# A change to a kernel

A Trainium2 kernel in Tile. Each change is traced through the code before it is run; then its result is given, and at the end why.

## The inputs

From the reference program:

~~~python
kernel_name = 'mk_decoder_preln_d1_seqx_r4_f31d9e'
~~~

The reference program's inputs, by name, type and shape:

~~~text
x: float32 [16, 128, 1024]
ctx_4096: float32 [16, 128, 1024]
L0_attn_Wqkv: float32 [1024, 768]
L0_attn_bqkv: float32 [768]
L0_attn_Wo: float32 [256, 1024]
L0_attn_bo: float32 [1024]
L0_xattn_Wq: float32 [512, 128]
L0_xattn_Wk: float32 [512, 128]
L0_xattn_Wv: float32 [512, 128]
L0_xattn_Wo: float32 [128, 512]
L0_xattn_bo: float32 [128]
L0_xattn_g: float32 [1, 128, 1]
L0_ffn_gate_Wq: int32 [2752, 512]
L0_ffn_up_Wq: int32 [2752, 512]
L0_ffn_down_Wq: int32 [1024, 1376]
L0_ffn_gate_scale: float32 [2752, 16]
L0_ffn_gate_zero: float32 [2752, 16]
L0_ffn_up_scale: float32 [2752, 16]
L0_ffn_up_zero: float32 [2752, 16]
L0_ffn_down_scale: float32 [1024, 43]
L0_ffn_down_zero: float32 [1024, 43]
~~~

## The kernel

This version passes the check below. Parts that the changes do not touch are left out, as marked.

~~~python
import math
from collections import deque
from contextlib import ExitStack
import concourse.bass as bass
import concourse.tile as tile
from concourse import mybir
from concourse.bass import ds, ts
from concourse.masks import make_identity
from concourse._compat import with_exitstack
F32 = mybir.dt.float32
I32 = mybir.dt.int32
AF = mybir.ActivationFunctionType
ALU = mybir.AluOpType
AX = mybir.AxisListType
PSUM = bass.MemoryType.PSUM
P = 128
B, S, C = 16, 128, 1024
DH = C // 4
HEADS, DIM_HEAD = 8, 64
HIDDEN = HEADS * DIM_HEAD
INTER = 2752
GROUP = 64
EPS = 1e-5
CC = C // P
NB = C // P
TB = 512
BPT = TB // S
NT = B // BPT
# ... lines 29 to 34 stand in the diff
RB = len(BLOCKS) - 1
RW = BLOCKS[RB][1]
REST = 2 * RW - P
SUBS = [(start + s * w, w) for start, w in BLOCKS[:RB] for s in range(2)]
SUBS += [(BLOCKS[RB][0], P), (BLOCKS[RB][0] + P, REST)]
class InOrder:
    def __init__(self, tc, engine):
        self._tc, self._engine = tc, engine
    def __getattr__(self, name):
        fn = getattr(self._engine, name)
        return lambda *args, **kw: self._tc.keep_in_program_order(fn(*args, **kw))
@with_exitstack
def decoder_layer(
    ctx: ExitStack,
    tc: tile.TileContext,
    x: bass.AP,
    cx: bass.AP,
    cxt: bass.AP,
    wqkv: bass.AP,
    bqk: bass.AP,
    bv: bass.AP,
    wo: bass.AP,
    bo: bass.AP,
    xwq: bass.AP,
    xwk: bass.AP,
    xwv: bass.AP,
    xwo: bass.AP,
    xbo: bass.AP,
    xg: bass.AP,
    gq: bass.AP,
    gsz: bass.AP,
    uq: bass.AP,
    usz: bass.AP,
# ... lines 68 to 74 stand in the diff
    small = ctx.enter_context(tc.tile_pool(name="small", bufs=4))
    soon = ExitStack()
    xres = soon.enter_context(tc.tile_pool(name="xres", bufs=1, reuse_waits="tile"))
    ident = const.tile([P, P], F32, name="ident")
    make_identity(nc, ident)
    X = []
    def residual_tiles(pool, batches):
        for b in batches[::2]:
            t = pool.tile([P, 2, C], F32, name=f"X{b}", tag=f"X{b}")
            X.extend((t[:, 0], t[:, 1]))
    residual_tiles(xres, range(HB))
    late = ExitStack()
    xlate = late.enter_context(tc.tile_pool(name="xlate", bufs=1, side="right", reuse_waits="tile"))
    residual_tiles(xlate, range(HB, B))
    mv = stat.tile([P, B, 2], F32, name="mv")
    rstd = stat.tile([P, B], F32, name="rstd")
    mhalf = const.tile([P, BPT], F32, name="mhalf")
    nc.vector.memset(mhalf, -0.5)
    def row_stats(b, vector=nc.vector):
        st = small.tile([P, 2, 6], F32, name="bnst")
        for h in range(2):
            vector.bn_stats(st[:, h, :], X[b][:, ts(h, 512)])
        vector.bn_aggr(mv[:, b, :], st)
    def row_rstd(b0, n, vector=nc.vector):
        r = rstd[:, ds(b0, n)]
        vector.tensor_scalar(r, mv[:, ds(b0, n), 1], EPS, None, ALU.add)
        nc.gpsimd.tensor_tensor(r, r, mhalf[:, :n], ALU.pow)
    def normalise(dst, src, b):
        nc.vector.tensor_scalar(
            dst, src, mv[:, b, 0:1], rstd[:, b : b + 1], ALU.subtract, ALU.mult
        )
    shift = stat.tile([P, B], F32, name="shift")
    def row_shift(b, vector):
        vector.scalar_tensor_tensor(
            shift[:, b : b + 1], mv[:, b, 0:1], -1.0, rstd[:, b : b + 1], ALU.mult, ALU.mult
        )
    def normalise_act(dst, src, b):
        nc.scalar.activation(
            dst, src, AF.Identity, bias=shift[:, b : b + 1], scale=rstd[:, b : b + 1]
        )
    pools = {}
    def prep_pools(stack, name, c, ahead):
        for key, bufs in (("a", 3), ("c", c), ("raw", ahead + 1), ("sz", ahead + 1)):
            pools[key] = stack.enter_context(
                tc.tile_pool(name=f"{name}_{key}", bufs=bufs, side="right", reuse_waits="tile")
            )
    dram = ctx.enter_context(tc.tile_pool(name="wdram", bufs=1, space=bass.MemoryType.DRAM))
    wprep = {}
    def load_raw(blk, mat, s):
        start, w = BLOCKS[blk]
        raw = pools["raw"].tile([P, 512], I32, name="raw")
        if mat == "d":
            raw, sz = raw[:w], pools["sz"].tile([P, 2, 512], F32, name="szd")[:w]
            nc.sync.dma_start(raw, dq[ds(start // 2, w), ts(s, 512)])
            for g in range(w // 32):
                row = dsz[start // GROUP + g, ts(s, 1024)].rearrange("(t f) -> t f", t=2)
                nc.sync.dma_start(sz[ts(g, 32)], row.partition_broadcast(32))
            return raw, *(sz[:, t].unsqueeze(1).to_broadcast([w, 2, 512]) for t in range(2))
        matrices = {"g": (gq, gsz), "u": (uq, usz)}
        sz = pools["sz"].tile([P, 2, P], F32, name="sz")
        raw = raw.rearrange("p (j f) -> p j f", j=JC)
        if mat == "r":
            parts = [(m, *SUBS[-1]) for m in "gu"]
        elif mat == "m":
# ... lines 139 to 141 left out
        at = 0
        for m, off, w in parts:
            q, szs = matrices[m]
            nc.sync.dma_start(raw[:, :, ds(at, w)], q[:, :, ds(off, w)])
            nc.sync.dma_start(
                sz[:, :, ds(at, w)], szs[:, ds(2 * off, 2 * w)].rearrange("p (t f) -> p t f", t=2)
            )
            at += w
        scale, zero = (sz[:, t].unsqueeze(1).to_broadcast([P, 2 * JC, P]) for t in range(2))
        return raw, scale, zero
    def prepare(jobs, ahead, queue, vector=nc.vector):
        units = [(blk, mat, s) for blk, mat in jobs for s in range(1 if mat == "r" else 2)]
        loads = deque(load_raw(*u) for u in units[:ahead])
# ... lines 155 to 158 left out
        for k, (blk, mat, s) in enumerate(units):
# ... lines 160 to 164 left out
            if k + ahead < len(units):
                loads.append(load_raw(*units[k + ahead]))
            pair = pools["a"].tile([P, 2, 512], F32, name="pa")[: size[0]]
# ... lines 168 to 172 left out
            ):
                A[(n, s) if mat == "d" else (s, n)] = pair[:, n]
                nib = pair[:, n].bitcast(I32)
                vector.tensor_scalar(
                    nib if mat == "d" else nib.rearrange("p (j f) -> p j f", j=JC), raw, *ops
                )
            if mat != "d":
                pair = pair.rearrange("p n (j f) -> p (n j) f", f=P)
            vector.tensor_tensor(pair, pair.bitcast(I32), zero, ALU.subtract)
            vector.tensor_tensor(pair, pair, scale, ALU.mult)
            yield
            if mat == "r":
                out = wprep[blk, mat] = dram.tile([2, *size], F32, name="wr0", tag="wr0")
                for n in range(2):
                    stores.append((out[n], A[0, n]))
# ... lines 188 to 190 left out
            out = wprep[blk, mat] = dram.tile(
                [7, *size], F32, name=f"w{mat}{blk}", tag=f"w{mat}{blk}"
            )
            def store(q, t):
                stores.append((out[(DOWN if mat == "d" else GATE).index(q)], t))
# ... lines 196 to 224 left out
        ps = psum.tile([P, 512], F32, name="mm")
# ... lines 226 to 243 left out
    ag = give_pool.enter_context(tc.tile_pool(name="a_g", bufs=1, reuse_waits="tile"))
    with (
        tc.tile_pool(name="a_w", bufs=1) as aw,
        tc.tile_pool(name="a_1", bufs=1) as a1,
        tc.tile_pool(name="a_2", bufs=2) as a2,
        tc.tile_pool(name="a_ps", bufs=5, space=PSUM) as aps,
        tc.tile_pool(name="a_tr", bufs=3, space=PSUM) as atr,
    ):
# ... lines 252 to 268 left out
        def turn_half(xn, xnT, b, h):
            tr = atr.tile([P, 4, P], F32, name="tr")
# ... lines 271 to 273 left out
        def turn(b, xnT):
            xn = a2.tile([P, C], F32, name="xn")
            normalise(xn, X[b], b)
            nc.vector.tensor_copy(*turn_half(xn, xnT, b, 0))
            nc.scalar.copy(*turn_half(xn, xnT, b, 1))
        def first_rows(xnT):
# ... lines 280 to 284 left out
            def rows(b):
                xn = a2.tile([P, C], F32, name="xn")
                row_shift(b, vector)
                normalise_act(xn, X[b], b)
                halves[b] = turn_half(xn, xnT, b, 0)
                nc.scalar.copy(*turn_half(xn, xnT, b, 1))
            def copy(b):
                vector.tensor_copy(*halves[b])
# ... lines 293 to 309 left out
        def query_key(f, xnT, qkT, ps=None, tokens=slice(None)):
            if ps is None:
                ps = aps.tile([P, TB], F32, name="mm")
# ... lines 313 to 324 left out
            ps = aps.tile([P, DH], F32, name="mm")
# ... lines 326 to 334 left out
        def weigh(qkT):
            scale = 1.0 / math.sqrt(DH)
            ps = aps.tile([P, BPT, S], F32, name="mm")
            for i in range(BPT):
                for d in range(2):
                    nc.tensor.matmul(
                        ps[:, i, :],
                        qkT[:, d, ts(i, S)],
                        qkT[:, 2 + d, ts(i, S)],
# ... lines 344 to 346 left out
            nmax = small.tile([P, BPT], F32, name="nmax")
            nc.vector.tensor_reduce(nmax, ps, AX.X, ALU.max, negate=True)
            nc.vector.tensor_scalar(nmax, nmax, scale, None, ALU.mult)
            at = a1.tile([P, BPT, S], F32, name="at")
            den = small.tile([P, BPT], F32, name="den")
            for i in range(BPT):
                nc.scalar.activation(
                    at[:, i, :],
                    ps[:, i, :],
                    AF.Exp,
                    bias=nmax[:, i : i + 1],
                    scale=scale,
                    accum_out=den[:, i : i + 1],
                )
            nc.vector.reciprocal(den, den)
            nc.vector.tensor_tensor(
                at, at, den.unsqueeze(2).to_broadcast([P, BPT, S]), ALU.mult
            )
            return at
        def turn_weights(at):
            tr = atr.tile([P, BPT, S], F32, name="tr")
            for i in range(BPT):
                nc.tensor.transpose(tr[:, i, :], at[:, i, :], ident)
            atT = a1.tile([P, BPT, S], F32, name="atT")
            nc.vector.tensor_copy(atT, tr)
            return atT
        def attend(atT, v):
            oT = ag.tile([P, 2, TB], F32, name="oT")
            for d in range(2):
                ps = aps.tile([P, BPT, S], F32, name="mm")
                for i in range(BPT):
                    nc.tensor.matmul(
                        ps[:, i, :], v[:, i, ts(d, P)], atT[:, i, :], start=True, stop=True
                    )
                nc.scalar.copy(oT[:, d, :], ps.rearrange("p i s -> p (i s)"))
# ... lines 382 to 388 left out
        for t in range(NT):
            xnT = xnTs.pop()
            more = t + 1 < NT
            if more:
                xnTs.append(a2.tile([P, CC, TB], F32, name="xnT"))
# ... lines 394 to 398 left out
            if t == 0:
                for f in range(4):
                    halves[f] = aps.tile([P, TB], F32, name="mm")
                    query_key(f, xnT, qkT, halves[f], ts(0, TB // 2))
            for f in range(4):
                if t == 0:
                    query_key(f, xnT, qkT, halves[f], ts(1, TB // 2))
# ... lines 406 to 408 left out
                if more:
                    if oT is not None:
                        give((t - 1) * BPT + f, oT)
                    turn((t + 1) * BPT + f, xnTs[0])
# ... lines 413 to 439 left out
    PASSES = (HB, 0)
    xt_all = [
        dram.tile([HB, 4, 4, Q, 2, JC, Q], F32, name=f"xt{p}", tag=f"xt{p}") for p in range(2)
    ]
    x_all = dram.tile([B, P, C], F32, name="x_all", tag="x_all")
    blocks = {}
    TOKENS = TB // Q
    def block_loads(p, blocks):
        for n, half in ((0, 0), (1, 0), (1, 1), (0, 1)):
            for i in range(2):
                src = xt_all[p][ds(half * BPT + 2 * i, 2), :, :, :, n]
                tc.keep_in_program_order(
                    nc.sync.dma_start(
                        blocks[n, half][:, ts(i, TOKENS // 2)],
                        src.rearrange("b a c i j t -> (c i) (b a) j t"),
                    )
                )
                yield
    def new_blocks(pool, tag):
        return {
            (n, half): pool.tile([P, TOKENS, JC, Q], F32, name=f"b{n}{half}", tag=tag(2 * n + half))
            for n in range(2)
# ... lines 462 to 468 stand in the diff
        xt = xt_all[PASSES.index(b - b % HB)][b % HB]
        for a in range(4):
            nc.sync.dma_start(
                xt[a].rearrange("c i n j t -> i c (n j t)"),
                kt[ts(a, Q)].rearrange("i c m t -> i c (m t)"),
            )
    units, sides = ExitStack(), ExitStack()
    def unit_pool(name, bufs, **kw):
        return units.enter_context(tc.tile_pool(name=name, bufs=bufs, reuse_waits="tile", **kw))
    def side_pool(name, bufs, **kw):
        return sides.enter_context(
            tc.tile_pool(name=name, bufs=bufs, side="right", reuse_waits="tile", **kw)
        )
# ... lines 482 to 498 stand in the diff
    def tick():
        for p in pend:
            p[0] -= 1
        due = [p for p in pend if p[0] <= 0]
        for p in due:
            pend.remove(p)
        for p in due:
            p[1]()
    if True:
        wq_sb = bw.tile([P, HIDDEN], F32, name="wq_sb")
        wk_sb = bw.tile([P, HIDDEN], F32, name="wk_sb")
        wvo = b0.tile([P, 2, 4, S], F32, name="wvo", tag="xn2")
        wv_sb, xwo_sb = wvo[:, 0], wvo[:, 1]
        g_sb = bs.tile([P, HEADS, S], F32, name="g_sb")
        xbo_sb = bs.tile([P, 1], F32, name="xbo_sb")
        gs_sb = bs.tile([P, 1], F32, name="gs_sb")
        ones = bs.tile([P, P], F32, name="ones")
        nc.sync.dma_start(wk_sb, xwk)
        nc.sync.dma_start(wq_sb, xwq)
        nc.sync.dma_start(wv_sb, xwv.rearrange("(r p) s -> p r s", p=P))
        nc.sync.dma_start(xwo_sb, xwo.rearrange("(r p) o -> p r o", p=P))
        nc.sync.dma_start(xbo_sb, xbo)
# ... lines 521 to 526 stand in the diff
            for e in range(2):
                ps = bps.tile([P, 4, S], F32, name="mm")
                for r in range(4):
                    tensor.matmul(
                        ps[:, r, :],
                        wv_sb[ts(e, D), r, :],
                        xwo_sb[ts(e, D), r, :],
                        start=True,
                        stop=True,
                    )
                dst = g_sb.rearrange("p (r e) o -> p e r o", e=2)[:, e]
                nc.scalar.mul(dst, ps, D**-0.5)
        def load_ctx(b):
            c = bcx.tile([P, C], F32, name="cx")
            nc.sync.dma_start(c, cx[b])
# ... lines 542 to 574 stand in the diff
            for i in range(2):
                tensor.matmul(
# ... lines 577 to 643 stand in the diff
                rows = X[b].rearrange("p (g j e n) -> p n j g e", g=16, j=JC, n=2)[:, n]
# ... lines 645 to 657 stand in the diff
                    out["y"] = b1.tile([P, C], F32, name="y")
                    out["sq"] = b1.tile([P, C], F32, name="sq")
                if part == 0:
                    bank[h] = bps.tile([P, 512], F32, name="mm")
                ps, y, sq = bank[h], out["y"], out["sq"]
# ... lines 663 to 670 stand in the diff
                if part == 0:
                    return
                nc.scalar.activation(y[:, ts(h, 512)], ps, AF.Identity, bias=xbo_sb)
                nc.scalar.activation(sq[:, ts(h, 512)], ps, AF.Square, bias=xbo_sb)
            def norms():
                y, sq = out["y"], out["sq"]
                for h in range(2):
                    ps = bps.tile([P, 512], F32, name="mm")
                    tensor.matmul(ps, ones, sq[:, ts(h, 512)], start=True, stop=True)
                    nc.scalar.activation(sq[:, ts(h, 512)], ps, AF.Ln)
                nc.scalar.activation(sq, sq, AF.Exp, scale=-0.5)
                steps = (scale, add, stats, lambda: row_shift(b, vector), lambda: turned(b))
                for n, step in enumerate(steps):
                    later(when[5] + n * when[6], step)
            def scale():
                y, sq = out["y"], out["sq"]
                vector.scalar_tensor_tensor(y, sq, 1e12, y, ALU.min, ALU.mult)
            def add():
                vector.scalar_tensor_tensor(X[b], out["y"], gs_sb, X[b], ALU.mult, ALU.add)
            def stats():
                row_stats(b, vector)
                row_rstd(b, 1, vector)
            for k in range(4):
                later(when[k], lambda k=k: piece(*divmod(k, 2)))
            later(when[4], norms)
        def rows(b):
            xn = b0.tile([P, C], F32, name="xn2", tag="xn2")
            row_shift(b, vector)
            normalise_act(xn, X[b], b)
            return xn
        T0 = {}
        def operand(q):
            b12 = blocks[0, 1]
            if q == 7:
                T0[7] = b12
                vector.tensor_tensor(b12, blocks[1, 1], b12, ALU.subtract)
                return
            t = T0[q] = xres.tile(
                [P, TOKENS, JC, Q], F32, name=f"T{q}", tag={5: "X0", 6: "X2", 4: "X4"}[q]
            )
            a, b = {
                5: (b12, blocks[0, 0]),
                6: (blocks[1, 1], T0.get(5)),
                4: (blocks[1, 0], T0.get(6)),
            }[q]
            vector.tensor_tensor(t, a, b, ALU.subtract)
        batches = [p + i for p in PASSES for i in range(HB)]
        ctxs = {b: load_ctx(b) for b in batches[:2]}
        wo_again = []
        for d in range(2):
            wo_again.append(bqs.tile([P, C], F32, name="wo_again", tag="qs"))
            nc.sync.dma_start(wo_again[d], wo[ts(d, P)])
        mix_weights()
        xns = {batches[0]: rows(batches[0])}
        for n in range(2 * BPT):
            later(
# ... lines 727 to 755 stand in the diff
    OW = C // 4
    INNER = (1, 5, 6, 7, 3, 4, 2)
    tail = ExitStack()
    h_all = {}
    def new_h(blk, q, half):
        if (blk, q, half) not in h_all:
            w = BLOCKS[blk][1]
            h_all[blk, q, half] = dram.tile(
                [w, TB], F32, name=f"h{blk}_{q}{half}", tag=f"h{blk}_{q}{half}"
            )
    def open_down():
        for key, bufs in (("lq", 5 * NI), ("wq0", NI)):
            pools[key] = tail.enter_context(
                tc.tile_pool(name=f"d_{key}", bufs=bufs, side="right", reuse_waits="tile")
            )
    def operands(oq):
        lb, wb = {}, {}
        for kc, half in ((0, 1), (0, 0), (1, 1), (1, 0)):
            for i in range(NI):
                t = lb[kc, half, i] = pools["lq"].tile([P, TB], F32, name="lq")
                nc.sync.dma_start(t, h_all[2 * i + kc, oq, half])
            if half == 0 and f"wq{kc}" in pools:
                load_right(oq, kc, wb)
        return lb, wb, {}, {}
    def load_right(oq, kc, wb):
        for i in range(NI):
            t = wb[kc, i] = pools[f"wq{kc}"].tile([P, 512], F32, name="wq")
            nc.sync.dma_start(t, wprep[2 * i + kc, "d"][DOWN.index(oq)])
    def direct(lb, wb, L, W):
        for i in range(NI):
            L[1, i], L[2, i], L[4, i] = lb[0, 0, i], lb[1, 0, i], lb[1, 1, i]
            W[1, i], W[2, i], W[3, i] = wb[0, i][:, :OW], wb[1, i][:, :OW], wb[1, i][:, OW:]
    second = ExitStack()
    with ExitStack() as gs:
        def pool(name, bufs, **kw):
            return gs.enter_context(tc.tile_pool(name=name, bufs=bufs, reuse_waits="tile", **kw))
        cw = pool("c_w", 5)
        ct = pool("c_t", 4)
        ch = pool("c_h", 8)
# ... lines 795 to 800 stand in the diff
            down = deque((blk, "d") for blk in range(len(BLOCKS)))
            for blk in range(EARLY, len(BLOCKS)):
                jobs += [(blk, mat) for mat in ("gu" if blk < RB else "rm")]
                jobs.append(down.popleft())
            jobs += down
            rest = prepare(jobs, 2, nc.sync, vector)
            banks.append(pool("c_u", 4, space=PSUM, side="right"))
        cxb = rest = None
        AHEAD = 4
        SEQUENCE = [(mat, q) for mat in "gu" for q in GATE]
        LAST = [("r", n) for n in range(2)] + [("m", q) for q in GATE]
# ... lines 812 to 823 left out
        loaded, waiting = deque(), deque()
        def load_weights(queue=nc.sync):
            if to_load:
# ... lines 827 to 830 left out
                loaded.append((wt, len(todo)))
# ... lines 832 to 834 left out
        def next_weights():
            if not waiting:
                wt, k = next_tile()
                waiting.extend(wt[:, n].rearrange("p (j f) -> p j f", j=JC) for n in range(k))
            return waiting.popleft()
        stores = deque()
        def store(blk, q, half, t, delay=2, row=0):
            new_h(blk, q, half)
            stores.append([delay, h_all[blk, q, half][ds(row, t.shape[0])], t])
        def put_stores(now=False, queue=nc.sync):
            for st in stores:
                st[0] -= 1
            while stores and (now or stores[0][0] < 0):
                queue.dma_start(*stores.popleft()[1:])
        def combine_h(blk, half, h00, h10, h01, h11, engine, delay=2):
# ... lines 850 to 855 left out
            return [
                lambda: comb(7, h00, h01, ALU.subtract),
                lambda: comb(5, h01, h11, ALU.add),
                lambda: comb(6, made[5], h00, ALU.subtract),
                lambda: comb(3, h10, made[6], ALU.subtract),
            ]
        def outer_operand(T, q):
            b12 = blocks[0, 1]
            if q == 7:
                vector.tensor_tensor(b12, T[3], b12, ALU.subtract)
# ... lines 866 to 868 left out
            t = T[q] = pool.tile([P, TOKENS, JC, Q], F32, name=f"T{q}", tag=tag)
            a, b = {5: (b12, T[1]), 6: (T[3], T.get(5)), 4: (T[2], T.get(6))}[q]
            vector.tensor_tensor(t, a, b, ALU.subtract)
        def products(T, got, tensor=tensor):
            bank, kept = {}, {}
            def keep(q, ps):
                t = kept[q] = ct.tile([P, TB], F32, name="k", tag=f"k{q}", bufs=2 if q == 1 else 1)
                nc.scalar.copy(t, ps)
            def product(q):
                wt = next_weights()
                put_stores()
                first = {6: 1, 5: 1, 3: 1, 4: 7}.get(q, q)
                if first == q:
                    banks.rotate(1)
                    bank[q] = banks[0].tile([P, TB], F32, name=f"p{q}", tag="gu")
                ps = bank[first]
                for j in range(JC):
                    tensor.matmul(
# ... lines 887 to 890 left out
                        stop=(q in (2, 3, 4) and j == JC - 1),
                        skip_group_check=True,
# ... lines 893 to 895 left out
                elif q == 2:
                    got((0, 0), ps, kept[1])
                elif q == 5:
                    got((1, 1), ps, kept[7])
                elif q == 4:
                    got((1, 0), ps, kept[6])
                elif q == 3:
                    got((0, 1), ps, None)
            return product
        def one_block(blk, T, between):
            sg = {}
            def gate(k, bank, add):
                t = sg[k] = ct.tile([P, TB], F32, name="sg", tag="sg")
                if add is None:
                    nc.scalar.activation(t, bank, AF.Silu)
                else:
                    vector.tensor_tensor(t, bank, add, ALU.add)
                    nc.scalar.activation(t, t, AF.Silu)
            def up(k, bank, add):
                t = ch.tile([P, TB], F32, name="h", tag="h")
                if add is None:
                    vector.tensor_tensor(t, bank, sg[k], ALU.mult)
                else:
                    vector.tensor_tensor(t, bank, add, ALU.add)
                    vector.tensor_tensor(t, t, sg[k], ALU.mult)
# ... lines 921 to 927 left out
        def last_block(ps, T, between):
            keys = {0: (1, 2), 1: ("e", 4)}[ps]
            bank, up, done = {}, {}, {}
# ... lines 931 to 934 left out
            def small(half, x, u):
# ... lines 936 to 938 left out
                def mult():
                    rows = ds(REST, REST)
# ... lines 941 to 944 left out
            def half_product(p, w, q, start, stop):
                for j in range(JC):
                    tensor.matmul(
# ... lines 948 to 952 left out
                        skip_group_check=True,
# ... lines 954 to 956 left out
            for p in range(2):
                banks.rotate(1)
                bank[p] = banks[0].tile([P, TB], F32, name=f"p{p}", tag="gu")
# ... lines 960 to 1002 left out
        HT = TB // 2
        class Operands:
            def __init__(self, T, kept):
                self.T, self.kept, self.R, self.pool = T, kept, {}, None
            def inner_right(self, q):
# ... lines 1008 to 1013 left out
                def comb(k):
                    if k == 7:
                        tag = self.kept.get(q, "ti")
                        pool = {"ti": self.pool, "X4": xres}.get(tag, xlate)
                        R[q] = pool.tile(
# ... lines 1019 to 1022 left out
                            bufs=1 if self.kept else 2,
# ... lines 1024 to 1049 left out
        def two_levels(ps, pairs, operands, between=lambda q: None):
# ... lines 1051 to 1053 left out
            wide = [P, 4, 2, HT]
# ... lines 1055 to 1062 left out
            def multiply(n, p):
                L, bank = state[n]["L"], state[n]["bank"]
                q = OUTERS[n][1]
                set_ = {6: 1, 5: 1, 3: 1, 4: 7}.get(p, p)
                if set_ == p:
                    bank[p] = banks[n % 2].tile([P, 2, HT], F32, name=f"q{p}", tag="gu")
                dst = bank[set_]
                for m in range(2):
                    for c in range(CHUNKS):
                        tensor.matmul(
# ... lines 1073 to 1077 left out
                            skip_group_check=True,
# ... lines 1079 to 1085 left out
            def got(n, ib, p, add):
# ... lines 1087 to 1091 left out
                U, V, C = (sums.get(x) for x in "UVC")
# ... lines 1093 to 1109 left out
            def finish(i, q):
                C = sums["C"]
                s, half = {2: (0, 0), 3: (0, 1), 7: (1, 1), 4: (1, 0)}[q]
                scalar.activation(C[:, :, 0], C[:, :, 0], AF.Silu)
                def mult(f):
                    t = ch.tile([P, 2, HT], F32, name="h", tag="h")
                    pair = C[:, ts(f, 2)]
# ... lines 1117 to 1147 left out
            for n, (i, q) in enumerate(OUTERS):
                last = n + 1 == len(OUTERS)
                if q in (1, 5):
                    sums["U" if q == 1 else "V"] = place.tile(
                        wide, F32, name="U" if q == 1 else "V"
# ... lines 1153 to 1226 left out
        T = T0
# ... lines 1228 to 1256 left out
        for blk in order:
# ... lines 1258 to 1267 left out
            if blk == 2 * PAIRS[0] - 1:
                first_operands.pool = deep.enter_context(
                    tc.tile_pool(name="c_d", bufs=1, reuse_waits="tile")
# ... lines 1271 to 1279 left out
        second_operands.pool = deep.enter_context(
            tc.tile_pool(name="c_d2", bufs=1, side="right", reuse_waits="tile")
# ... lines 1282 to 1296 left out
    with ExitStack() as dst:
        def pool(name, bufs, **kw):
            return dst.enter_context(tc.tile_pool(name=name, bufs=bufs, reuse_waits="tile", **kw))
# ... lines 1300 to 1305 left out
        wide = [P, BPT, OW]
        U, V = {}, {}
# ... lines 1308 to 1349 left out
        def residual(oq, ib):
            bs, cols = place(oq, ib)
# ... lines 1352 to 1357 left out
        def got(oq, ib, src, add=None, extra=None):
            v = p = nc.vector.tensor_tensor
            xt = residual(oq, ib) if oq in (2, 3, 7) else None
# ... lines 1361 to 1368 left out
            if oq == 4 and add is None:
                for i in range(BPT):
                    v(m[:, i], src[:, i], u[:, i], ALU.add)
                    bs, cols = place(oq, ib)
# ... lines 1373 to 1387 left out
            if add is not None:
# ... lines 1389 to 1396 left out
                elif oq == 4:
                    v(m, m, u, ALU.add)
            if xt is not None:
                p(m, m, xt, ALU.add)
            if oq in (2, 3, 7, 4):
                bs, cols = place(oq, ib)
                outs.append((out[bs, :, cols].rearrange("b p c -> p b c"), m))
# ... lines 1404 to 1407 left out
        for n, oq in enumerate(DOWN):
# ... lines 1409 to 1416 left out
            bank, kept = {}, {}
            def multiply(bank, pairs, start, stop):
                for i in range(BPT):
                    for c, (l, w) in enumerate(pairs):
                        nc.tensor.matmul(
                            bank[:, i, :],
                            l[:, ts(i, S)],
# ... lines 1424 to 1426 left out
                            skip_group_check=True,
                        )
            for iq in INNER:
                set_ = {2: 1, 3: 5, 4: 7}.get(iq, iq)
                if set_ == iq:
                    bank[iq] = dps[iq].tile(wide, F32, name=f"po{iq}")
                pairs = [(L[iq, i], W[iq, i]) for i in range(NI)]
                more = {2: (0, 0), 3: (0, 1), 4: (1, 0)}.get(iq)
                if more is not None:
                    pairs.append((lr[more[0]], wr[:, ts(more[1], OW)]))
                ps = bank[set_]
                multiply(ps, pairs, set_ == iq, iq == 6 or more is not None)
# ... lines 1439 to 1441 left out
                if iq == 1:
                    t = kept["u"] = dt.tile(wide, F32, name="iu")
                    nc.scalar.copy(t, ps)
                elif iq == 5:
                    combine(3, *now)
                elif iq == 6:
                    t = kept["u"]
                    nc.vector.tensor_tensor(t, ps, t, ALU.add)
                    kept["v"] = dt.tile(wide, F32, name="iv", bufs=1)
                    nc.vector.tensor_tensor(kept["v"], bank[5], t, ALU.add)
                elif iq == 7:
                    extra = dps[6].tile(wide, F32, name="po6")
                    multiply(extra, [(lr[1], wr[:, OW:])], True, True)
                    got(oq, (1, 1), ps, kept["v"], extra)
                elif iq == 3:
                    got(oq, (0, 1), ps, kept["u"])
                elif iq == 4:
# ... lines 1459 to 1461 left out
                if after is not None and iq in (7, 3, 4):
# ... lines 1463 to 1466 left out
def kernel(**inputs):
# ... lines 1468 to 1475 left out
    def bytes_of(q):
        rows = q[order].T.reshape(16, JC, 8, INTER)
        return rows.transpose(0, 2, 1, 3).reshape(P, JC, INTER)
# ... lines 1479 to 1487 left out
    data = {
        "x": a["x"],
        "cx": a["ctx_4096"],
        "cxt": a["ctx_4096"].transpose(0, 2, 1).reshape(B, NB, P, S).transpose(0, 2, 1, 3),
# ... lines 1492 to 1500 left out
        "xbo": a["L0_xattn_bo"].reshape(S, 1),
        "xg": a["L0_xattn_g"].reshape(S, 1),
# ... lines 1503 to 1505 left out
        "usz": scale_zero(a["L0_ffn_up_scale"], a["L0_ffn_up_zero"]),
        "dq": a["L0_ffn_down_Wq"].T,
        "dsz": down_sz,
    }
    nc = bacc.Bacc("TRN2", target_bir_lowering=False, num_devices=1)
    arrays, args = {}, []
    for name, v in data.items():
        v = np.ascontiguousarray(v)
        arrays[f"in_{name}"] = v
        args.append(
            nc.dram_tensor(f"in_{name}", v.shape, mybir.dt.from_np(v.dtype), kind="ExternalInput").ap()
# ... lines 1517 to 1522 stand in the diff
~~~

## The check

Each version is built for the chip and then run in the instruction-level simulator with its race detector on. The run must end, and the outputs must be finite and agree with the reference within bounds. A version can fail by a data race, a semaphore race, a deadlock, NaN or inf, wrong values, a read of memory that it has not written, or a refusal by the build. The simulator fills memory that was never written with NaN and refuses most reads of bytes that still belong to an earlier tile. Tile gives a tile its slot at its first write; tiles of one tag take their slots in the order in which the code first writes them, while other ready work may be reordered; a deadlock over slots is found when the kernel is built.

## Change 1, to the kernel above

~~~diff
--- before.py
+++ after.py
@@ -29,6 +29,7 @@
 JC = C // 2 // P
 HB = B // 2
 Q = 32
+LIMIT = 1e18
 GATE = (1, 7, 6, 2, 5, 4, 3)
 DOWN = (1, 2, 6, 5, 3, 7, 4)
 BLOCKS = [(b * 2 * P, min(P, (INTER - b * 2 * P) // 2)) for b in range(-(-INTER // (2 * P)))]
@@ -68,7 +69,9 @@
     dq: bass.AP,
     dsz: bass.AP,
     out: bass.AP,
+    flag: bass.AP = None,
 ):
+    plain = flag is not None
     nc = tc.nc
     const = ctx.enter_context(tc.tile_pool(name="const", bufs=1))
     stat = ctx.enter_context(tc.tile_pool(name="stat", bufs=1))
@@ -462,7 +465,7 @@
             for half in range(2)
         }
     def turn_rows(b, xn, pool):
-        kt = pool.tile([P, 4, 2 * JC, Q], F32, name="xt")
+        kt = pool.tile([P, 4, 2 * JC, Q], F32, name="kt")
         vector.transpose(
             kt.rearrange("p c m t -> p m c t"), xn.rearrange("p m (c i) -> p m c i", c=4)
         )
@@ -482,17 +485,17 @@
     bcx = unit_pool("b_cx", 2)
     bw = unit_pool("b_w", 1)
     b0 = unit_pool("b_0", 2)
-    bkt = unit_pool("b_kt", 2)
+    bek = unit_pool("b_ek", 3)
+    bas = unit_pool("b_as", 1)
     b3 = unit_pool("b_3", 3)
+    bkt = side_pool("b_kt", 3)
     bpk = unit_pool("b_k", 2, space=PSUM)
     bs = side_pool("b_s", 1)
-    bct = side_pool("b_ct", 3)
-    bkh = side_pool("b_kh", 3)
-    bqs = side_pool("b_qs", 7)
+    bct = side_pool("b_ct", 2)
+    bqs = side_pool("b_qs", 5)
     b1 = side_pool("b_1", 1)
     b2 = side_pool("b_2", 2)
-    bps = side_pool("b_ps", 2, space=PSUM)
-    btr = side_pool("b_tr", 2, space=PSUM)
+    bps = side_pool("b_ps", 3, space=PSUM)
     pend = deque()
     def later(n, fn):
         pend.append([n, fn])
@@ -521,6 +524,24 @@
         nc.sync.dma_start(gs_sb, xg)
         vector.tensor_scalar(gs_sb, gs_sb, math.sqrt(S), None, ALU.mult)
         vector.memset(ones, 1.0)
+        if plain:
+            totals = [bs.tile([P, 2 * HEADS], F32, name=f"total{n}") for n in range(2)]
+            for t in totals:
+                nc.gpsimd.memset(t, 0.0)
+        def note(*both):
+            if plain:
+                for t, v in zip(totals, both):
+                    t = t[:, : v.shape[1]]
+                    nc.gpsimd.tensor_tensor(t, t, v, ALU.add)
+        def raise_flag():
+            within = [small.tile([P, 1], F32, name=f"within{n}") for n in range(2)]
+            for w, t in zip(within, totals):
+                vector.tensor_reduce(w, t, AX.X, ALU.add)
+                vector.tensor_scalar(w, w, LIMIT, None, ALU.is_le)
+            vector.tensor_tensor(within[0], within[0], within[1], ALU.mult)
+            ps = bps.tile([P, 1], F32, name="mm")
+            tensor.matmul(ps, ones, within[0], start=True, stop=True)
+            vector.tensor_copy(flag, ps[0:1])
         tc.keep_in_program_order(nc.scalar.preload_act_table_set("natural_log_exp_and_others"))
         def mix_weights():
             D = DIM_HEAD
@@ -542,33 +563,88 @@
             ct = bct.tile([P, NB, S], F32, name="cxt")
             nc.sync.dma_start(ct, cxt[b])
             return c, ct
-        def key_unit(c_sb, oc, kh, part, ksum):
+        def key_shift(c_sb):
+            shift = bas.tile([P, 4, P], F32, name="kshift")
+            for oc in range(4):
+                ps = bpk.tile([P, 2, 512], F32, name="kq")
+                for h in range(2):
+                    tensor.matmul(
+                        ps[:, h, :], wk_sb[:, ts(oc, P)], c_sb[:, ts(h, 512)], start=True, stop=True
+                    )
+                nmax = small.tile([P, 1], F32, name="knmax")
+                vector.tensor_reduce(nmax, ps, AX.XY, ALU.max, negate=True)
+                vector.tensor_copy(shift[:, oc], nmax.to_broadcast([P, P]))
+            return shift
+        def key_unit(ctx, p, st):
+            c_sb, ct = ctx
+            if p == 0 and not plain:
+                st["shift"] = key_shift(c_sb)
             ps = bpk.tile([P, 2, 512], F32, name="kq")
-            for h in range(2):
+            for i in range(2):
                 tensor.matmul(
-                    ps[:, h, :], wk_sb[:, ts(oc, P)], c_sb[:, ts(h, 512)], start=True, stop=True
+                    ps[:, i, :], c_sb[:, ts(2 * p + i, P)], wk_sb, start=True, stop=plain
                 )
-            nmax = small.tile([P, 1], F32, name="knmax")
-            vector.tensor_reduce(nmax, ps, AX.XY, ALU.max, negate=True)
-            ke = b0.tile([P, 2, 512], F32, name="ke")
-            nc.scalar.activation(ke, ps, AF.Exp, bias=nmax, accum_out=ksum[:, oc : oc + 1])
-            if oc % 2 == 0:
-                part[:] = [dram.tile([4, Q, 4, 2, NB, Q], F32, name="kd", tag="kd", bufs=2)]
-            (kd,) = part
-            def turn():
-                kt = bkt.tile([P, 4, NB, Q], F32, name="kt")
-                vector.transpose(
-                    kt.rearrange("p c n j -> p n c j"),
-                    ke.rearrange("p h (n c j) -> p (h n) c j", c=4, j=Q),
+                for r in () if plain else range(4):
+                    tensor.matmul(
+                        ps[:, i, ts(r, P)],
+                        st["shift"][:, r],
+                        ident,
+                        start=False,
+                        stop=(r == 3),
+                        skip_group_check=True,
+                    )
+            ek = bek.tile([P, 2, 512], F32, name="ek")
+            nc.scalar.activation(ek, ps, AF.Exp)
+            def use():
+                if p == 0:
+                    st["ps"] = bps.tile([P, HIDDEN], F32, name="kx", bufs=1)
+                    st["ek"] = ek
+                for i in range(2):
+                    tensor.matmul(
+                        st["ps"],
+                        ct[:, 2 * p + i, :],
+                        ek[:, i],
+                        start=(p == i == 0),
+                        stop=(p == 3 and i == 1),
+                    )
+                if p == 1:
+                    st["sum"] = bas.tile([P, 2, 512], F32, name="ksum")
+                    vector.tensor_tensor(st["sum"], st["ek"], ek, ALU.add)
+                elif p > 1:
+                    vector.tensor_tensor(st["sum"], st["sum"], ek, ALU.add)
+                if p == 3:
+                    t = st["sum"]
+                    vector.tensor_tensor(t[:, 0], t[:, 0], t[:, 1], ALU.add)
+                    st["kc"] = b1.tile([P, HIDDEN], F32, name="kc")
+                    nc.scalar.copy(st["kc"], st["ps"])
+                    later(2, lambda: mix(st))
+            later(2, use)
+        def mix(st):
+            D = DIM_HEAD
+            ks = bps.tile([P, 4], F32, name="mm")
+            for r in range(4):
+                tensor.matmul(
+                    ks[:, r : r + 1], st["sum"][:, 0, ts(r, P)], ones[:, 0:1], start=True, stop=True
                 )
-                nc.sync.dma_start(kd[:, :, :, oc % 2].rearrange("p i c n j -> (p i) c n j"), kt)
-                if oc % 2 == 1:
-                    t = kh[oc // 2] = bkh.tile([P, 4, 2, NB, Q], F32, name="kh")
-                    for c in range(4):
-                        nc.sync.dma_start(
-                            t[ts(c, Q)], kd[:, :, c].rearrange("p i o n j -> i p o n j")
-                        )
-            later(2, turn)
+            ksum, krec = (small.tile([P, 4], F32, name=name) for name in ("ksum", "krec"))
+            vector.tensor_copy(ksum, ks)
+            vector.reciprocal(krec, ksum)
+            note(ksum, krec)
+            kc = st["kc"]
+            mp = bps.tile([P, 4, S], F32, name="mm")
+            for r in range(4):
+                for e in range(2):
+                    tensor.matmul(
+                        mp[ts(e, D), r, :],
+                        kc[:, ds(r * P + e * D, D)],
+                        g_sb[:, 2 * r + e, :],
+                        start=True,
+                        stop=True,
+                    )
+            st["m"] = b2.tile([P, 4, S], F32, name="m_sb")
+            vector.tensor_tensor(
+                st["m"], mp, krec.unsqueeze(2).to_broadcast([P, 4, S]), ALU.mult
+            )
         def query_unit(xn, pair, qs):
             wide = [P, 2 * HEADS, DIM_HEAD]
             ps = bpk.tile([P, 2, 512], F32, name="kq")
@@ -577,67 +653,37 @@
                     ps[:, i, :], xn[:, ts(2 * pair + i, P)], wq_sb, start=True, stop=True
                 )
             heads = ps.rearrange("p i (h d) -> p (i h) d", d=DIM_HEAD)
-            mx = small.tile([P, 2 * HEADS], F32, name="qmx")
-            vector.tensor_reduce(mx, heads, AX.X, ALU.max)
             qe = b3.tile(wide, F32, name="qe")
-            vector.tensor_tensor(qe, heads, mx.unsqueeze(2).to_broadcast(wide), ALU.subtract)
-            nc.scalar.activation(qe, qe, AF.Exp)
+            if plain:
+                nc.scalar.activation(qe, heads, AF.Exp)
+            else:
+                mx = small.tile([P, 2 * HEADS], F32, name="qmx")
+                vector.tensor_reduce(mx, heads, AX.X, ALU.max)
+                vector.tensor_tensor(qe, heads, mx.unsqueeze(2).to_broadcast(wide), ALU.subtract)
+                nc.scalar.activation(qe, qe, AF.Exp)
             def weigh():
-                den = small.tile([P, 2 * HEADS], F32, name="qden")
+                den, rec = (small.tile([P, 2 * HEADS], F32, name=n) for n in ("qden", "qrec"))
                 vector.tensor_reduce(den, qe, AX.X, ALU.add)
-                vector.reciprocal(den, den)
-                nc.gpsimd.tensor_tensor(qe, qe, den.unsqueeze(2).to_broadcast(wide), ALU.mult)
+                vector.reciprocal(rec, den)
+                nc.gpsimd.tensor_tensor(qe, qe, rec.unsqueeze(2).to_broadcast(wide), ALU.mult)
+                note(den, rec)
             def turn():
-                qt = bqs.tile([P, 4, 2 * P], F32, name="qs", tag="qs")
-                qs.append(qt)
-                qf = qe.rearrange("p (i r e) d -> p i r (e d)", i=2, e=2)
-                for i in range(2):
-                    tr = btr.tile([P, 4, P], F32, name="tr")
-                    for r in range(4):
-                        tensor.transpose(tr[:, r, :], qf[:, i, r], ident)
-                    nc.scalar.copy(qt[:, :, ts(i, P)], tr)
+                kt = bkt.tile([P, 4, NB, Q], F32, name="kt")
+                vector.transpose(
+                    kt.rearrange("p c n j -> p n c j"),
+                    qe.rearrange("p h d -> p (h d)").rearrange("p (n c j) -> p n c j", c=4, j=Q),
+                )
+                kd = dram.tile([4, Q, 4, NB, Q], F32, name="kd", tag="kd", bufs=3)
+                nc.sync.dma_start(kd.rearrange("a i c n j -> (a i) c n j"), kt)
+                def load():
+                    qt = qs[pair] = bqs.tile([P, 4, NB, Q], F32, name="qs", tag="qs")
+                    for c in range(4):
+                        nc.sync.dma_start(
+                            qt[ts(c, Q)], kd[:, :, c].rearrange("a i n j -> i a n j")
+                        )
+                later(1, load)
             later(2, weigh)
             later(4, turn)
-        def context(ct, kh, ksum, m_sb, when):
-            kc = b1.tile([P, HIDDEN], F32, name="kc")
-            bank = {}
-            def piece(pair, part):
-                if part == 0:
-                    bank[pair] = bps.tile([P, HIDDEN // 2], F32, name="mm")
-                ps = bank[pair]
-                for nb in range(4 * part, 4 * part + 4):
-                    tensor.matmul(
-                        ps,
-                        ct[:, nb, :],
-                        kh[pair][:, :, :, nb, :].rearrange("n p o j -> n (p o) j"),
-                        start=(nb == 0),
-                        stop=(nb == NB - 1),
-                    )
-                if part == 1:
-                    nc.scalar.copy(
-                        kc[:, ts(pair, HIDDEN // 2)].rearrange("s (o p j) -> s o p j", o=2, j=Q),
-                        ps.rearrange("s (p o j) -> s o p j", o=2, j=Q),
-                    )
-            def mix():
-                D = DIM_HEAD
-                krec = small.tile([P, 4], F32, name="krec")
-                vector.reciprocal(krec, ksum)
-                mp = bps.tile([P, 4, S], F32, name="mm")
-                for r in range(4):
-                    for e in range(2):
-                        tensor.matmul(
-                            mp[ts(e, D), r, :],
-                            kc[:, ds(r * P + e * D, D)],
-                            g_sb[:, 2 * r + e, :],
-                            start=True,
-                            stop=True,
-                        )
-                vector.tensor_tensor(
-                    m_sb, mp, krec.unsqueeze(2).to_broadcast([P, 4, S]), ALU.mult
-                )
-            for k in range(4):
-                later(when[k], lambda k=k: piece(*divmod(k, 2)))
-            later(when[4], mix)
         def turned(b):
             xn = b1.tile([P, 2 * JC, P], F32, name="xn3")
             for n in range(2):
@@ -645,13 +691,13 @@
                 dst = xn[:, ts(n, JC)].rearrange("p j (g e) -> p j g e", g=16)
                 normalise_act(dst, rows, b)
             nc.gpsimd.dma_start(x_all[b], X[b])
-            later(2, lambda: turn_rows(b, xn, b1))
+            later(2, lambda: turn_rows(b, xn, bkt))
             if b == B - 1:
                 blocks.update(new_blocks(xlate, lambda k: f"X{HB + 2 * k}"))
                 loads = block_loads(0, blocks)
                 for n in range(8):
                     later(7 + 2 * n, lambda: next(loads))
-        def project_out(b, qs, m_sb, when):
+        def project_out(b, qs, st, when):
             out, bank = {}, {}
             def piece(h, part):
                 if h == part == 0:
@@ -663,8 +709,8 @@
                 for r in range(4):
                     tensor.matmul(
                         ps[:, ts(part, 2 * P)],
-                        m_sb[:, r, :],
-                        qs[2 * h + part][:, r, :],
+                        st["m"][:, r, :],
+                        qs[2 * h + part].rearrange("p a (i r) j -> p r i a j", r=4)[:, r],
                         start=(r == 0),
                         stop=(r == 3),
                     )
@@ -727,29 +773,32 @@
                 n + 1,
                 lambda n=n: give_half(B - BPT + n // 2, n % 2, oT, wo_again, bps, tensor, vector),
             )
+        keys = {b: {} for b in batches}
+        for oc in range(4):
+            key_unit(ctxs[batches[0]], oc, keys[batches[0]])
+            tick()
         for k, b in enumerate(batches):
-            kh, part, qs = {}, [], []
-            ksum = b2.tile([P, 4], F32, name="ksum")
-            m_sb = b1.tile([P, 4, S], F32, name="m_sb")
-            if k + 2 < B:
-                when = (8, 9, 13, 14, 16), (18, 19, 20, 21, 23, 1, int(k + 3 < B))
-            elif k + 1 < B:
-                when = (8, 9, 13, 14, 16), (17, 17, 18, 18, 20, 1, 0)
+            ahead = batches[k + 1 : k + 3]
+            qs = {}
+            if len(ahead) == 2:
+                when = (12, 13, 14, 15, 16, 1, 1)
+            elif ahead:
+                when = (12, 13, 14, 15, 16, 1, 0)
             else:
-                when = (8, 9, 11, 12, 13), (14, 14, 15, 15, 16, 1, 0)
-            context(ctxs[b][1], kh, ksum, m_sb, when[0])
-            project_out(b, qs, m_sb, when[1])
-            if k + 1 < B:
-                later(5, lambda n=batches[k + 1]: xns.update({n: rows(n)}))
-            for n, q in {B - 3: [(5, 5)], B - 2: [(3, 7), (7, 6)], B - 1: [(10, 4)]}.get(k, ()):
+                when = (10, 10, 11, 11, 12, 1, 0)
+            project_out(b, qs, keys[b], when)
+            if ahead:
+                later(5, lambda n=ahead[0]: xns.update({n: rows(n)}))
+            if len(ahead) == 2:
+                later(2, lambda n=ahead[1]: ctxs.update({n: load_ctx(n)}))
+            for n, q in {B - 3: [(5, 5)], B - 2: [(3, 7), (7, 6)], B - 1: [(6, 4)]}.get(k, ()):
                 later(n, lambda q=q: operand(q))
             for oc in range(4):
-                key_unit(ctxs[b][0], oc, kh, part, ksum)
-                tick()
+                if ahead:
+                    key_unit(ctxs[ahead[0]], oc, keys[ahead[0]])
+                    tick()
                 query_unit(xns[b], oc, qs)
                 tick()
-            if k + 2 < B:
-                ctxs[batches[k + 2]] = load_ctx(batches[k + 2])
     units.close()
     give_pool.close()
     NI = RB // 2
@@ -795,6 +844,8 @@
         banks = deque([pool("c_g", 4, space=PSUM)])
         def attention_done():
             nonlocal rest
+            if plain:
+                raise_flag()
             sides.close()
             prep_pools(second, "f", 4, 2)
             jobs = []
@@ -1517,6 +1568,11 @@
         )
     res = nc.dram_tensor("out_0", (B, S, C), F32, kind="ExternalOutput").ap()
     with tile.TileContext(nc) as tc:
-        decoder_layer(tc, *args, res)
+        with tc.tile_pool(name="flag", bufs=1) as fp:
+            flag = fp.tile([1, 1], I32, name="flag")
+            decoder_layer(tc, *args, res, flag)
+            rows_within = nc.values_load(flag, min_val=0, max_val=P)
+            with tc.If(rows_within < P):
+                decoder_layer(tc, *args, res)
     r = run_bass_kernel_spmd(nc, [arrays], core_ids=[0])
     return r.results[0]["out_0"]
~~~

### Trace

1. The hunks in order.
- LIMIT and a `flag` argument; `plain = flag is not None`.
- `turn_rows` renames its tile to "kt".
- Pools: `bek` 3, `bas` 1, `bkt` 3 (now right side), `bct` 2, `bqs` 5, `bps` 3; `bkh` and `btr` go.
- `totals`, `note` and `raise_flag` are new.
- `key_unit` puts tokens on partitions, with `key_shift`, `use` and `mix`.
- `query_unit` has a plain and a non-plain exp; its turn goes through `kd` to `qs`; `context` goes.
- `project_out` takes `st`.
- Schedule: four key units before the loop, keys one batch ahead, and no key unit or its tick in the last batch.
- `attention_done` calls `raise_flag`.
- `decoder_layer` is traced twice, the second time under `tc.If` with no flag.

2. PSUM banks. `bpk` holds 2 tiles of 4 KiB, so 4 banks. `bps` holds 3 for "mm" and 1 for "kx" (`bufs=1`), so 4. The sum is 8 of 8. `c_g` takes 4 after `units.close()` has freed `bpk`. This fits.

3. SBUF. Left: "ke" 8 KiB and `bkt` 8 KiB go; `bek` 12 KiB and "ksum" 4 KiB come, plus "kshift" 2 KiB in the non-plain trace. Right: `bkh` 12, `bqs` 8, `bct` 4 and "xt" 4 KiB go; `bkt` 12 KiB and about 2 KiB for a second `m` come. The growth is small, and the full total cannot be formed from the printed lines.

4. Key arithmetic. `c_sb[:, ts(2 * p + i, P)]` as stationary and `wk_sb` as moving give [tokens, 512]. `ct[:, 2 * p + i, :]` holds the same 128 tokens. "kx" is [S, 512], starting at p = i = 0 and stopping at p = 3, i = 1, alone in its bank. `ks` sums tokens through `ones`, giving hidden units on partitions, the layout that `krec` needs for `mp`. In `ks` each start clears bits of the bank, not data, as the Trainium skill's PSUM page states, and each column is one matmul. The values agree.

5. Query turn. `kt[a*32+i, c, n, j]` is `qe[a*32+j, n*128+c*32+i]`. The load puts this at `qt[c*32+i, a, n, j]`. The view `p a (i r) j -> p r i a j` at r yields 256 tokens in order, with hidden unit c*32+i on the partition. This matches `m`.

6. Tick counts for keys. `later(n)` made before a tick fires on the n-th following tick. Batch 0: p0 is used at tick 2, p1 at 3, p2 at 4, p3 at main tick 1, and `mix` runs at main tick 3. `ek` of p3 takes the slot of p0, last read at tick 3, before p3 is traced. In a middle batch p0 is used at tick 2 and p3 at tick 8, with `mix` at tick 2 of the next batch. The next `st["sum"]` is written at tick 4 and the next "kx" starts at tick 2, after its copy at tick 8. `load_ctx` at tick 2 follows the last use of the slot's old `ct`. No overlap appears.

7. `qs`. Middle batch: loads at ticks 6, 8, 10 and 12; pieces at 12 to 15 read pairs 0 to 3. The next batch's loads are at 14, 16, 18 and 20. With 5 slots, the load at 16 takes the slot read at 12. Fine. `T[4]` into "X4" comes at tick 120 + 6 = 126. Batch k = 13 runs norms at 104 + 16 = 120 and `turned` at 125, so X5 is read before then.

8. `b3`, three "qe" slots, with the turn as last reader through `later(4, turn)`. Middle batch: pair q is traced before tick 2q+2 and turned at 2q+5. Pair q+3 is traced before 2q+8. Safe there.

9. Does that hold in the last batch? `if ahead:` guards both `key_unit` and its `tick()`, so only one tick falls between query units. Call its ticks L1 to L4. Pair 3 of k = 14 is traced before that batch's tick 8; its turn counts down at 8, L1, L2 and fires at L3. Pair 0 of k = 15 is traced before L1, pair 1 before L2, pair 2 before L3. The qe order is k14q3, q0, q1, q2, so q2 needs the slot of k14q3. Its write is traced before L3, but the read that frees the slot is traced in L3. Pair 3 likewise needs pair 0's slot, whose turn fires at L4, after pair 3 is traced.

10. Does reordering rescue this? In the plain trace q2's first write is `nc.scalar.activation(qe, heads, AF.Exp)`. The transpose of k14q3 is on `vector` and depends on nothing from q2, so it can run while the exp waits. No cycle shows there.

11. In the second trace, `plain` is false and the first write is `vector.tensor_tensor(qe, heads, mx..., ALU.subtract)`. The freeing read is `vector.transpose(kt..., qe...)`, on the same `vector`. The assignment of `vector` is in unprinted lines, but it is a name apart from `nc.vector`, and `InOrder` wraps an engine so that each call goes through `keep_in_program_order`. Under that wrapper the subtract of q2 must precede the transpose of k14q3, while the subtract waits for the slot that this transpose frees. That is a cycle. The `If` branch is scheduled even if it would never run, so the cycle is met at build.

12. The remaining places. `raise_flag` reads `totals`, which are memset in full, and `ones`, both before `sides.close()`. Row counts sum to 128, so the `If` is not taken for moderate inputs. `note` on GpSimd touches SBUF only. In the non-plain key unit the shift matmuls add onto banks started by the first matmul. Each `kd` is read one tick after its write. These close.

13. Weighing. The slot cycle in the last batch of the non-plain trace is independent of data and needs only `vector` to be in program order. It would be found while the kernel is built, before any value is computed. The forecast is a deadlock; the one doubt is the unprinted assignment of `vector`.

Verdict before the run: it deadlocks (chance of passing: 14 in 100).

### Result

The version deadlocked.

~~~text
DeadlockException: Deadlock detected!
Tile qe_18120 (needed by I-18123, InstTensorTensor from kernel.py::46) is waiting for a slot of tag 'qe' (without tag= or offset=, a tile's tag is its name) of pool 'b_3' (bufs=3); all of that tag's slots are held by qe_18037, qe_18063, qe_18081.
Tile w_18259 (needed by I-18260, InstDMACopy from kernel.py::881) is waiting for a slot of tag 'w' (without tag= or offset=, a tile's tag is its name) of pool 'c_w' (bufs=5); all of that tag's slots are held by w_18190, w_18193, w_18196, w_18199, w_18202.
If the tiles on a line above must be live at the same time, raise bufs= for their tag or give some of them another tag.
  line 1570, in kernel: with tile.TileContext(nc) as tc:
~~~

## Trying a fix

Steps 9 and 11 found it: qe_18120, needed by I-18123 (InstTensorTensor), is the subtract of pair 2, and qe_18037, qe_18063 and qe_18081 fill 'b_3'. The 'w' line is likely a follow-on. Turning one tick earlier frees slots in time without more SBUF.

~~~diff
--- before.py
+++ after.py
@@ -684,5 +684,5 @@
                 later(1, load)
             later(2, weigh)
-            later(4, turn)
+            later(3, turn)
         def turned(b):
             xn = b1.tile([P, 2 * JC, P], F32, name="xn3")
~~~

The turn of k14q3 now fires at L2, before pair 2 is traced, and that of pair 0 at L3, before pair 3. The weighing still precedes each turn. Middle loads to qs move to ticks 5, 7, 9, 11; the next batch's load at 15 follows the read at 12, so 5 slots suffice. No space is added. The remaining risk is a fault behind the 'w' line or in values, in the left-out lines. Chance of passing: 79 in 100.

The patched version passed the check.

The pass confirms that firing the turn one tick earlier removes the deadlock; the "w" line went with it, though left-out lines hide how the two were tied. The patched version was not run on a chip. The patch cures the fault. It gives up one tick between `weigh` and `turn` in every batch and both traces, where only the last two batches needed it. A fourth buffer for `b3` was another place, at 4 KiB more.

## Why change 1 failed

The deciding rule, from the code and the message, is that a write kept in program order cannot wait for a slot that is freed only by a later instruction kept in that same order on its engine. Before the change every query unit was accompanied by two ticks, since `key_unit` and its `tick()` ran in the last batch too, so `later(4, turn)` was always issued in time for three "qe" slots.

On a chip. The build stops while the instructions are being ordered, so no program exists and nothing reaches a chip.

The trace in hindsight. The forecast was right, and for the real cause. Steps 9 and 11 hold when recounted.

One figure in step 3 is false: "`bkh` 12". The tile is [P, 4, 2, NB, Q], which is 2048 floats or 8 KiB, and three of them make 24 KiB, so more space was freed than stated. "The growth is small" in the same step is false as well: the listed tiles give up 56 KiB a partition and take about 32 KiB, so the total shrinks, and it does so even with the figure of 12.

Step 11 rested on the unprinted assignment of `vector`. The location kernel.py::46 settles that doubt, since it counts to the lambda that calls `keep_in_program_order`. The message also bears out step 10's split, because the waiting instruction is a TensorTensor.

The second conflict in step 9, pair 3 against pair 0, is likewise absent from the patched version: that turn falls at L3, before pair 3 is traced.

To carry over. When a change makes a tick conditional in a loop that postpones work by tick counts, recount for the iterations without it whether each rotating tile's last read is still issued before the write that reuses its slot, above all where both are kept in program order on one engine.
